# Residual convolution, group normalisation and a four-layer Fourier operator over images

A Trainium2 kernel in raw Bass, and a series of changes to it. Each change is traced through the code, then its result is given.

For each image the sync engine loads `x`, the vector engine normalises it, and 8 chunks of `col` patches feed two chained convolution matmuls whose result plus `x` is stored in `x1_d`. A normalised copy goes through `x1n_d` into the lift matmuls, and then through four layers, each made of a row transform, a column transform, mode mixing, an inverse transform and a mixing matmul. A last loop of `NFC` = 11 trips splits rows of `hmem` into float32r operands through `z3`, runs `fc1` and `fc2`, and adds the residual `xr` into `ob`, which the gpsimd queue stores. `arena`, `s1` and `hmem` are reused by successive stages. Ordering between engines and DMAs comes from counting semaphores; after setup their thresholds grow with the image, layer or trip, and some of them begin with a head start such as `HEAD_TM` = 6.

## The inputs

The reference program's inputs, by name, type and shape:

~~~text
x: float32 [32, 8, 256, 256]
L0_conv_W1: float32 [71, 32]
L0_conv_b1: float32 [32]
L0_conv_W2: float32 [32, 8]
L0_conv_b2: float32 [8]
L1_conv_fc0_w: float32 [4, 10, 4]
L1_conv_fc0_b: float32 [40]
L1_conv_w_w: float32 [4, 4, 10, 10]
L1_conv_w_b: float32 [4, 40]
L1_conv_sp_w1: float32 [4, 4, 10, 10, 12, 12, 2]
L1_conv_sp_w2: float32 [4, 4, 10, 10, 12, 12, 2]
L1_conv_betas: float32 [4, 4]
L1_conv_fc1_w: float32 [4, 128, 10]
L1_conv_fc1_b: float32 [512]
L1_conv_fc2_w: float32 [4, 2, 128]
L1_conv_fc2_b: float32 [8]
~~~

## The kernel

This version passes the check below.

~~~python
from contextlib import ExitStack
import numpy as np
import concourse.bass as bass
from concourse import mybir
from concourse.alu_op_type import AluOpType as ALU
F32 = mybir.dt.float32
F32R = mybir.dt.float32r
ACT = mybir.ActivationFunctionType
AXIS = mybir.AxisListType
C, H, W = 8, 256, 256
HID = 32
G, SC, WID = 4, 2, 10
CH = G * WID
LAYERS = 4
KX, KY = 24, 12
FF = 128
PIX = H * W
ROW2 = 2 * W
PAD = W + 2
NBLK, BROWS, BSTEP = 3, 88, 84
PAIRS = BROWS // 2
BPIX = BROWS * W
CHUNKS = 8
XGRP = 11
FCH = 4
NFC = PAIRS // FCH
EPS = 1e-5
SHRINK = 1.1
def fourier_tables():
    kx = np.concatenate([np.arange(KX // 2), np.arange(-KX // 2, 0)])
    ky = np.arange(KY)
    row = 2 * np.pi / H * np.outer(np.arange(H), kx)
    col = 2 * np.pi / W * np.outer(np.arange(W), ky)
    fwd_row = np.concatenate([np.cos(row), -np.sin(row)], 1).reshape(2, 128, 2 * KX).transpose(1, 0, 2)
    c, s = np.cos(col), np.sin(col)
    from_re = np.concatenate([np.stack([c, s], -1).reshape(W, -1), np.stack([-s, c], -1).reshape(W, -1)], 1)
    from_im = np.concatenate([np.stack([s, -c], -1).reshape(W, -1), np.stack([c, s], -1).reshape(W, -1)], 1)
    fwd_col = np.stack([from_re, from_im], 1).reshape(2, 128, 2, 4 * KY).transpose(1, 0, 2, 3)
    inv_row = np.zeros((128, 2, H))
    for g in range(G):
        inv_row[32 * g:32 * g + KX, 0] = np.cos(row).T
        inv_row[32 * g:32 * g + KX, 1] = np.sin(row).T
    weight = np.where(ky == 0, 1.0, 2.0)[:, None] / (H * W)
    inv_col = np.zeros((32 * NBLK, W))
    for k in range(NBLK):
        inv_col[32 * k:32 * k + KY] = weight * c.T
        inv_col[32 * k + KY:32 * k + 2 * KY] = -weight * s.T
    f = lambda a: np.ascontiguousarray(a, np.float32)
    return f(fwd_row), f(fwd_col), f(inv_row), f(inv_col)
def grid_rows():
    gx = np.linspace(0.0, 1.0, H, dtype=np.float32)
    gy = np.linspace(0.0, 1.0, W, dtype=np.float32)
    rows = [np.repeat(gx[BSTEP * k:BSTEP * k + BROWS], W) for k in range(NBLK)]
    return np.stack([*rows, np.tile(gy, BROWS)]).astype(np.float32)
def group_mean():
    g = (np.arange(128) % C) // SC
    return np.where(g[:, None] == g[None], G / 128.0, 0.0).astype(np.float32)
def split_signs():
    s = np.zeros((3 * CH, 3), np.float32)
    s[CH:2 * CH, 0] = 1.0
    s[2 * CH:, 1] = -1.0
    s[:CH, 2] = -1.0
    s[CH:, 2] = 1.0
    return s
def program(nc, nb, x, conv1_w, conv1_b, conv2_w, conv2_b, lift_w, lift_b, mix_w, mix_b, spec_w, betas, fc1_w, fc1_b,
          fc2_w, fc2_b, fwd_row, fwd_col, inv_row, inv_col, grid, gmean, signs, out):
    with ExitStack() as ctx:
        def sb(name, shape, dt=F32):
            return ctx.enter_context(nc.sbuf_tensor(name, shape, dt))
        def sem(name):
            return ctx.enter_context(nc.semaphore(name))
        zpad = nc.dram_tensor("zpad", [C, H + 2, PAD], F32, kind="Internal")
        x1_d = nc.dram_tensor("x1_d", [C, H, W], F32, kind="Internal")
        x1n_d = nc.dram_tensor("x1n_d", [C, H, W], F32, kind="Internal")
        h_d = nc.dram_tensor("h_d", [CH, H, W], F32, kind="Internal")
        hmem = sb("hmem", [128, BPIX])
        h = hmem[0:NBLK * CH, :]
        xt = hmem[:, 0:4096]
        x1t = hmem[:, 4096:8192]
        zt = hmem[:, 8192:12288]
        col = [hmem[:, 12288 + 4096 * n:16384 + 4096 * n] for n in range(2)]
        hid = [hmem[:, 20480 + 512 * n:20992 + 512 * n] for n in range(2)]
        arena = sb("arena", [128, 6144])
        xc = arena[0:28, 0:XGRP * ROW2]
        himg = [arena[:, 2560 * n:2560 * n + 2560] for n in range(2)]
        prod = arena[:, 0:2400]
        s1 = sb("s1", [128, 2 * 2 * WID * 128])
        s1v = s1[:, :].rearrange("p (h r c m) -> p h r c m", h=2, r=2, c=WID)
        z3 = [arena[0:3 * CH, 2048 * n:2048 * n + 2048] for n in range(3)]
        fsb = arena[:, 2400:2880].rearrange("p (c f) -> p c f", c=WID)
        act = [s1[:, 1024 * n:1024 * n + 1024] for n in range(2)]
        high = s1[0:3 * CH, 2048:3072]
        xr = s1[0:96, 3072:3584]
        ob = s1[0:96, 3584:4096]
        split = [sb(f"split{n}", [3 * CH, 1024], F32R) for n in range(2)]
        gst = sb("gst", [32 * NBLK, BROWS * NBLK * CH])
        gstv = gst[:, :].rearrange("p (y c) -> p y c", c=NBLK * CH)
        wspec = sb("wspec", [128, WID * WID * 2 * KY])
        c1w = sb("c1w", [128, 64]); c1b = sb("c1b", [128, 1]); c2w = sb("c2w", [128, 32]); c2b = sb("c2b", [128, 1])
        liftw = sb("liftw", [28, NBLK * CH]); hb = sb("hb", [NBLK * CH, 1 + LAYERS])
        mixw = sb("mixw", [NBLK * CH, LAYERS, NBLK * CH])
        mixl = sb("mixl", [NBLK * CH, NBLK * CH])
        layb = sb("layb", [NBLK * CH, 2])
        power = sb("power", [128, 1])
        idle = sb("idle", [128, 1])
        beta = sb("beta", [128, 12]); sp = sb("sp", [128, 12]); spt = sb("spt", [128, 12]); rsp = sb("rsp", [128, 12])
        fscale = sb("fscale", [128, LAYERS])
        f1w = sb("f1w", [3 * CH, G * FF], F32R); f1b = sb("f1b", [128, G])
        f2w = sb("f2w", [128, G, FCH, 32]); f2b = sb("f2b", [128, 1])
        fwdr = sb("fwdr", [128, 2, 2 * KX]); fwdc = sb("fwdc", [128, 2, 2, 4 * KY])
        invr = sb("invr", [128, 2, H]); invc = sb("invc", [32 * NBLK, W])
        gm = sb("gm", [128, 128]); sg = sb("sg", [3 * CH, 3])
        stats = sb("stats", [128, CHUNKS, 6]); mv = sb("mv", [128, 8])
        ot = sb("ot", [128, 2, 12, 32])
        PS = ctx.enter_context(nc.psum_tensor("PS", [128, 8, 512], F32))
        gnps = PS[:, 7, :]
        s_w = sem("weights_loaded"); s_set = sem("setup_vector"); s_sact = sem("setup_scalar")
        s_zero = sem("border_zeroed")
        s_x = sem("x_loaded"); s_stin = sem("stats_in"); s_stps = sem("stats_summed"); s_var = sem("variance")
        s_rstd = sem("rstd"); s_z = sem("z_ready"); s_zst = sem("z_stored")
        s_col = [sem("col0_loaded"), sem("col1_loaded")]
        s_mm1 = sem("conv1_done"); s_relu = sem("relu_done"); s_mm2 = sem("conv2_done"); s_x1 = sem("x1_chunk")
        s_x1st = sem("x1_stored"); s_xc = sem("lift_input")
        s_row = sem("rows_summed"); s_hrow = sem("rows_ready"); s_hst = sem("h_stored")
        s_himg = [sem("image0_loaded"), sem("image1_loaded")]; s_wsp = sem("spectral_weights")
        s_st1 = sem("row_transform"); s_s1ev = sem("row_transform_kept"); s_st2 = sem("column_transform")
        s_ot = sem("modes_mixed"); s_g = sem("inverse_rows"); s_gA = sem("inverse_rows_kept_scalar")
        s_gD = sem("inverse_rows_kept_vector")
        s_T = [sem(f"z3_{k}_loaded") for k in range(3)]
        s_tm = sem("operand_split"); s_fc1 = sem("fc1_done"); s_silu = sem("silu_done"); s_fc2 = sem("fc2_done")
        s_xr = sem("residual_loaded"); s_fo = sem("result_ready"); s_out = sem("result_stored")
        HEAD, HEAD_MM1, HEAD_TM = 8, 4, 6
        OUT_PER = NFC * NBLK * 16
        consts = [(c1w[:, :], conv1_w), (c1b[:, :], conv1_b), (c2w[:, :], conv2_w), (c2b[:, :], conv2_b),
                  (liftw[:, :], lift_w), (hb[:, 0:1], lift_b), (hb[:, 1:1 + LAYERS], mix_b), (mixw[:, :, :], mix_w),
                  (beta[:, :], betas), (arena[0:3 * CH, 0:G * FF], fc1_w), (f1b[:, :], fc1_b), (f2w[:, :, :, :], fc2_w),
                  (f2b[:, :], fc2_b), (fwdr[:, :, :], fwd_row), (fwdc[:, :, :, :], fwd_col), (invr[:, :, :], inv_row),
                  (invc[:, :], inv_col), (gm[:, :], gmean), (sg[:, :], signs)]
        raw1 = arena[0:3 * CH, 0:G * FF]
        half1 = arena[0:3 * CH, G * FF:2 * G * FF]
        SETUP_V = 4
        def inverse_parts(n):
            parts = []
            for slot in (n, n + 2):
                for k in range(NBLK):
                    y = BSTEP * k
                    src = PS[32 * slot:32 * slot + 2 * KY, 0:4, :].rearrange("p g (s y) -> p g s y", s=2)
                    dst = gstv[32 * k:32 * k + 2 * KY, :, CH * k:CH * k + CH].rearrange("p y (g o) -> p g o y", g=G)
                    parts.append((dst[:, :, slot:slot + 5:4, :], src[:, :, :, y:y + BROWS]))
                    if slot < 2:
                        parts.append((dst[:, :, 8 + slot, :], PS[32 * slot:32 * slot + 2 * KY, 4:8, y:y + BROWS]))
            return parts
        GP = [len(inverse_parts(n)) for n in range(2)]
        block = ctx.enter_context(nc.Block())
        def pieces(dram, img, m):
            return [bass.AP(dram, img + half * 128 * W + m * ROW2, [[PIX, C], [16 * W, CHUNKS], [1, ROW2]])
                    for half in range(2)]
        @block.sync
        def _(sp_):
            for dst, src in consts:
                sp_.dma_start(dst, src).then_inc(s_w, 16)
            sp_.wait_ge(s_set, 1)
            sp_.dma_start(bass.AP(zpad, 0, [[5547, 96], [1, 5547]]), gst[:, 0:5547]).then_inc(s_zero, 16)
            sp_.wait_ge(s_zero, 16)
            with sp_.Fori(0, nb) as i:
                sp_.wait_ge(s_out, i * OUT_PER)
                for m in range(8):
                    for half, src in enumerate(pieces(x, i * (C * PIX), m)):
                        p = 16 * m + 8 * half
                        sp_.dma_start(xt[p:p + 8, :].rearrange("p (a b) -> p a b", a=CHUNKS), src).then_inc(s_x, 16)
                sp_.wait_ge(s_z, i * 2 + 1)
                for m in range(8):
                    for half in range(2):
                        p = 16 * m + 8 * half
                        for r in range(2):
                            y = 128 * half + 2 * m + r
                            dst = bass.AP(zpad, (y + 1) * PAD + 1, [[(H + 2) * PAD, C], [16 * PAD, CHUNKS], [1, W]])
                            src = zt[p:p + 8, :].rearrange("p (a b) -> p a b", a=CHUNKS)[:, :, r * W:r * W + W]
                            sp_.dma_start(dst, src).then_inc(s_zst, 16)
                with sp_.Fori(0, CHUNKS // 2) as j:
                    for par in range(2):
                        if par == 0:
                            sp_.wait_ge(s_zst, (i + 1) * 512)
                        sp_.wait_ge(s_mm1, i * 32 + (j * 2 + par) * 4)
                        for half in range(2):
                            for dy in range(3):
                                for dx in (0, 2) if dy == 1 else (0, 1, 2):
                                    tap = 3 * dy + dx - (3 * dy + dx > 4)
                                    p = 64 * half + tap * C
                                    at = (j * 2 + par) * (16 * PAD) + (128 * half + dy) * PAD + dx
                                    sp_.dma_start(
                                        col[par][p:p + 8, :].rearrange("p (a b) -> p a b", b=W),
                                        bass.AP(zpad, at, [[(H + 2) * PAD, C], [PAD, 16], [1, W]]),
                                    ).then_inc(s_col[par], 16)
                sp_.wait_ge(s_x1, i * 8 + 8)
                for m in range(8):
                    for half, dst in enumerate(pieces(x1_d, 0, m)):
                        p = 16 * m + 8 * half
                        sp_.dma_start(dst, x1t[p:p + 8, :].rearrange("p (a b) -> p a b", a=CHUNKS)).then_inc(s_x1st, 16)
                sp_.wait_ge(s_z, i * 2 + 2)
                for m in range(8):
                    for half, dst in enumerate(pieces(x1n_d, 0, m)):
                        p = 16 * m + 8 * half
                        sp_.dma_start(dst, zt[p:p + 8, :].rearrange("p (a b) -> p a b", a=CHUNKS)).then_inc(s_x1st, 16)
                with sp_.Fori(0, PAIRS // XGRP) as j:
                    sp_.wait_ge(s_x1st, (i + 1) * 512)
                    sp_.wait_ge(s_row, i * 220 + j * XGRP)
                    for k in range(NBLK):
                        sp_.dma_start(xc[8 * k:8 * k + 8, :],
                                      bass.AP(x1n_d, j * (XGRP * ROW2) + k * BSTEP * W, [[PIX, C], [1, XGRP * ROW2]])
                                      ).then_inc(s_xc, 16)
                    sp_.dma_start(xc[24:28, :], grid[:, bass.ds(j * (XGRP * ROW2), XGRP * ROW2)]).then_inc(s_xc, 16)
                with sp_.Fori(0, LAYERS) as l:
                    sp_.wait_ge(s_ot, i * 4 + l)
                    sp_.dma_start(wspec[:, :], spec_w[bass.ds(l, 1), :, :].rearrange("a p n -> (a p) n")).then_inc(s_wsp, 16)
                    for q in range(PAIRS // XGRP):
                        sp_.wait_ge(s_hrow, i * 220 + l * 44 + XGRP * (q + 1))
                        for k in range(NBLK):
                            y0 = 2 * XGRP * q
                            n = min(2 * XGRP, (BSTEP if k < NBLK - 1 else BROWS) - y0)
                            sp_.dma_start(bass.AP(h_d, (BSTEP * k + y0) * W, [[PIX, CH], [1, n * W]]),
                                          hmem[CH * k:CH * k + CH, y0 * W:(y0 + n) * W]).then_inc(s_hst, 16)
                    sp_.wait_ge(s_hst, (i * 4 + l + 1) * 192)
                    for c in range(8):
                        if c >= 2:
                            sp_.wait_ge(s_st1, (i * 4 + l) * 8 + (c - 1))
                        for t in range(2):
                            sp_.dma_start(himg[c % 2].rearrange("p (t c x) -> p t c x", t=2, c=5)[:, t],
                                          bass.AP(h_d, 5 * c * PIX + t * 128 * W, [[W, 128], [PIX, 5], [1, W]])
                                          ).then_inc(s_himg[c % 2], 16)
                with sp_.Fori(0, NFC) as c:
                    sp_.wait_ge(s_hrow, i * 220 + 220)
                    for k in range(NBLK):
                        sp_.wait_ge(s_tm, i * 66 + c * 6 + (2 * k + 2))
                        for r in range(3):
                            sp_.dma_start(z3[k][CH * r:CH * r + CH, :],
                                          hmem[CH * k:CH * k + CH, bass.ds(c * (FCH * ROW2), FCH * ROW2)]
                                          ).then_inc(s_T[k], 16)
            sp_.wait_ge(s_out, nb * OUT_PER)
        @block.tensor
        def _(pe):
            pe.wait_ge(s_w, 16 * len(consts))
            pe.wait_ge(s_set, SETUP_V)
            pe.sem_inc(s_fc1, HEAD)
            pe.sem_inc(s_mm1, HEAD_MM1)
            with pe.Fori(0, nb) as i:
                def group_sums(n):
                    for r in range(2):
                        pe.wait_ge(s_stin, i * 4 + 2 * n + r + 1)
                        nc.tensor.matmul(gnps[:, r:r + 1], gm[:, :], mv[:, 3 * r:3 * r + 1],
                                         start=True, stop=True).then_inc(s_stps, 1)
                group_sums(0)
                with pe.Fori(0, CHUNKS // 2) as j:
                    for par in range(2):
                        chunk = i * 8 + j * 2 + par
                        pe.wait_ge(s_col[par], (i * 4 + j + 1) * 256)
                        def second(q):
                            pe.wait_ge(s_relu, chunk * 4 + q + 1)
                            if q == 0:
                                pe.wait_ge(s_x1, chunk)
                            mm = nc.tensor.matmul(PS[32 * q:32 * q + 32, 2, :], c2w[:, :], hid[q % 2],
                                                  start=True, stop=True, tile_position=(0, 32 * q))
                            if q == 3:
                                mm.then_inc(s_mm2, 1)
                        for q in range(4):
                            for u in range(2):
                                mm = nc.tensor.matmul(PS[64 * u:64 * u + 64, q % 2, :], c1w[:, :],
                                                      col[par][:, (2 * q + u) * ROW2:(2 * q + u + 1) * ROW2],
                                                      start=True, stop=True, tile_position=(0, 64 * u))
                            mm.then_inc(s_mm1, 1)
                            if q:
                                second(q - 1)
                        second(3)
                group_sums(1)
                with pe.Fori(0, PAIRS // XGRP) as j:
                    pe.wait_ge(s_xc, (i * 4 + j + 1) * 64)
                    for p in range(XGRP):
                        pe.wait_ge(s_hrow, i * 220 + j * XGRP + max(p - 3, 0))
                        mm = nc.tensor.matmul(PS[0:NBLK * CH, p % 4, :], liftw[:, :], xc[:, p * ROW2:(p + 1) * ROW2],
                                              start=True, stop=True).then_inc(s_row, 1)
                with pe.Fori(0, LAYERS) as l:
                    lay = i * 4 + l
                    for c in range(8):
                        pe.wait_ge(s_himg[c % 2], lay * 128 + (c // 2 + 1) * 32)
                        if c >= 2:
                            pe.wait_ge(s_s1ev, lay * 16 + 2 * (c - 1))
                        im = himg[c % 2].rearrange("p (t c x) -> p t c x", t=2, c=5)
                        for ch in range(5):
                            for xh in range(2):
                                at = (xh * 5 + ch) * 48
                                for t in range(2):
                                    mm = nc.tensor.matmul(PS[:, 4 + c % 2, at:at + 48], im[:, t, ch, 128 * xh:128 * xh + 128],
                                                          fwdr[:, t, :], start=t == 0, stop=t == 1)
                        mm.then_inc(s_st1, 1)
                    pe.wait_ge(s_s1ev, lay * 16 + 16)
                    for ch in range(WID):
                        n = 0
                        for xh in range(2):
                            for r in range(2):
                                mm = nc.tensor.matmul(PS[:, 6, ch * 48:ch * 48 + 48], s1v[:, xh, r, ch, :],
                                                      fwdc[:, xh, r, :], start=n == 0, stop=n == 3)
                                n += 1
                    mm.then_inc(s_st2, 1)
                    pe.wait_ge(s_ot, lay + 1)
                    for g in range(G):
                        for s in (2, 0, 1):
                            bank, at = (4 + g, 0) if s == 2 else (g, 256 * s)
                            for cs in range(2):
                                mm = nc.tensor.matmul(PS[:, bank, at:at + 256],
                                                      ot[32 * g:32 * g + 32, cs, 4 * s:4 * s + 4, :].rearrange("p a b -> p (a b)"),
                                                      invr[32 * g:32 * g + 32, cs, :], start=cs == 0, stop=cs == 1,
                                                      tile_position=(32 * g, 0))
                    mm.then_inc(s_g, 1)
                    pe.wait_ge(s_gA, lay * GP[0] + GP[0])
                    pe.wait_ge(s_gD, lay * GP[1] + GP[1])
                    for p in range(PAIRS):
                        if p >= 4:
                            pe.wait_ge(s_hrow, i * 220 + l * 44 + 44 + p - 3)
                        nc.tensor.matmul(PS[0:NBLK * CH, p % 4, :], mixl[:, :], h[:, p * ROW2:(p + 1) * ROW2],
                                         start=True, stop=True)
                        for r in range(2):
                            mm = nc.tensor.matmul(PS[0:NBLK * CH, p % 4, r * W:r * W + W], gstv[:, 2 * p + r, :], invc[:, :],
                                                  start=False, stop=True, skip_group_check=True)
                        mm.then_inc(s_row, 1)
                with pe.Fori(0, NFC) as c:
                    step = HEAD + (i * NFC + c) * 24
                    def fc2(s):
                        u, g = divmod(s, G)
                        k, half = divmod(u, 2)
                        pe.wait_ge(s_silu, (i * NFC + c) * 24 + s + 1)
                        if s == 0:
                            pe.wait_ge(s_fo, i * NFC + c)
                        for p in range(2):
                            mm = nc.tensor.matmul(PS[32 * k:32 * k + 32, 6, :], f2w[:, g, 2 * half + p, :],
                                                  act[s % 2][:, p * 512:p * 512 + 512],
                                                  start=g == 0 and half == 0 and p == 0, stop=g == 3 and half == 1 and p == 1,
                                                  tile_position=(0, 32 * k))
                        if s == 23:
                            mm.then_inc(s_fc2, 1)
                    for s in range(24):
                        u, g = divmod(s, G)
                        if g == 0:
                            pe.wait_ge(s_tm, i * 66 + c * 6 + (u + 1 + HEAD_TM))
                        for p in range(2):
                            mm = nc.tensor.matmul(PS[:, 2 * (s % 3) + p, :], f1w[:, g * FF:g * FF + FF],
                                                  split[u % 2][:, p * 512:p * 512 + 512], start=True, stop=True)
                        mm.then_inc(s_fc1, 1)
                        if s:
                            fc2(s - 1)
                    fc2(23)
        @block.scalar
        def _(act_):
            act_.wait_ge(s_w, 16 * len(consts))
            act_.wait_ge(s_set, 2)
            nc.scalar.activation(rsp[:, :], spt[:, :], ACT.Exp).then_inc(s_sact, 1)
            act_.wait_ge(s_set, 3)
            nc.scalar.activation(spt[:, :], sp[:, :], ACT.Ln).then_inc(s_sact, 1)
            act_.wait_ge(s_set, SETUP_V)
            def rows(lead, pass_, bias, scale, func, group=PAIRS):
                for p in range(PAIRS):
                    act_.wait_ge(s_row, lead + pass_ * 44 + p + 1)
                    bank = (p % group) % 4
                    nc.scalar.activation(h[:, p * ROW2:(p + 1) * ROW2], PS[0:NBLK * CH, bank, :], func,
                                         bias=bias, scale=scale).then_inc(s_hrow, 1)
            def transforms(lay):
                for c in range(8):
                    act_.wait_ge(s_st1, lay * 8 + (c + 1))
                    if c == 0:
                        act_.wait_ge(s_st2, lay)
                    o = 5 * (c % 2)
                    for xh in range(2):
                        src = PS[:, 4 + c % 2, xh * 240:xh * 240 + 240].rearrange("p (c r k) -> p c r k", c=5, r=2)
                        for r in range(2):
                            e = nc.scalar.activation(s1v[:, xh, r, o:o + 5, 32 * (c // 2):32 * (c // 2) + KX],
                                                     src[:, :, r, :], ACT.Identity)
                            if r:
                                e.then_inc(s_s1ev, 1)
                act_.wait_ge(s_g, lay + 1)
                for e in inverse_parts(0):
                    nc.scalar.activation(*e, ACT.Identity).then_inc(s_gA, 1)
            with act_.Fori(0, nb) as i:
                with act_.Fori(0, CHUNKS // 2) as j:
                    for n in range(8):
                        act_.wait_ge(s_mm1, i * 32 + j * 8 + (n + 1 + HEAD_MM1))
                        nc.scalar.activation(hid[n % 2], PS[:, n % 2, :], ACT.Relu, bias=c1b[:, 0:1]).then_inc(s_relu, 1)
                rows(i * 220, 0, hb[:, 0:1], 1.0, ACT.Identity, XGRP)
                with act_.Fori(0, LAYERS - 1) as l:
                    transforms(i * 4 + l)
                    rows(i * 220, l + 1, layb[:, 0:1], layb[:, 1:2], ACT.Silu)
                transforms(i * 4 + (LAYERS - 1))
                rows(i * 220, LAYERS, hb[:, LAYERS:LAYERS + 1], 1.0, ACT.Identity)
                with act_.Fori(0, NFC) as c:
                    for s in range(24):
                        g = s % G
                        act_.wait_ge(s_fc1, i * (24 * NFC) + c * 24 + (s + 1 + HEAD))
                        pair = 2 * (s % 3)
                        nc.scalar.activation(act[s % 2], PS[:, pair:pair + 2, :].rearrange("p a b -> p (a b)"), ACT.Silu,
                                             bias=f1b[:, g:g + 1], scale=sp[:, 8 + g:9 + g]).then_inc(s_silu, 1)
        @block.vector
        def _(dve):
            V = nc.vector
            dve.sem_inc(s_tm, HEAD_TM)
            V.memset(gst[:, :], 0.0)
            V.memset(s1[:, :], 0.0)
            V.memset(ot[:, :, :, :], 0.0)
            V.memset(power[:, :], -0.5)
            V.drain().then_inc(s_set, 1)
            dve.wait_ge(s_w, 16 * len(consts))
            V.tensor_scalar(sp[:, :], beta[:, :], -1.0, None, ALU.mult)
            V.drain()
            V.tensor_tensor(spt[:, :], beta[:, :], sp[:, :], ALU.min)
            V.drain().then_inc(s_set, 1)
            dve.wait_ge(s_sact, 1)
            V.tensor_scalar(sp[:, :], rsp[:, :], 1.0, None, ALU.add)
            V.drain().then_inc(s_set, 1)
            dve.wait_ge(s_sact, 2)
            V.tensor_scalar(sp[:, :], beta[:, :], 0.0, None, ALU.max)
            V.drain()
            V.tensor_tensor(sp[:, :], sp[:, :], spt[:, :], ALU.add)
            V.drain()
            V.tensor_scalar(sp[:, :], sp[:, :], 1e-20, SHRINK, ALU.max, ALU.mult)
            V.drain()
            V.reciprocal(rsp[:, :], sp[:, :])
            V.tensor_scalar(sp[:, :], sp[:, :], 1.0 / SHRINK, None, ALU.mult)
            V.drain()
            V.memset(fscale[:, 0:1], 1.0)
            V.tensor_copy(fscale[:, 1:LAYERS], rsp[:, 4:7])
            for l in range(LAYERS - 1):
                V.tensor_scalar(hb[:, l + 1:l + 2], hb[:, l + 1:l + 2], sp[0:NBLK * CH, l:l + 1], None, ALU.mult)
                V.tensor_scalar(mixw[:, l + 1, :], mixw[:, l + 1, :], rsp[0:NBLK * CH, l:l + 1], None, ALU.mult)
            for g in range(G):
                V.tensor_scalar(f1b[:, g:g + 1], f1b[:, g:g + 1], sp[:, 8 + g:9 + g], None, ALU.mult)
                V.tensor_scalar(f2w[:, g].rearrange("p a b -> p (a b)"), f2w[:, g].rearrange("p a b -> p (a b)"),
                                rsp[:, 8 + g:9 + g], None, ALU.mult)
            V.tensor_copy(half1.bitcast(F32R), raw1)
            V.drain()
            V.tensor_scalar(raw1, raw1, sg[:, 1:2], None, ALU.mult)
            V.drain()
            V.scalar_tensor_tensor(f1w[:, :], half1, sg[:, 2:3], raw1, ALU.mult, ALU.add)
            V.drain().then_inc(s_set, SETUP_V - 3)
            def normalise(t, n, i):
                V.bn_aggr(mv[:, 0:2], stats[:, :, :].rearrange("p a b -> p (a b)"))
                V.drain().then_inc(s_stin, 1)
                dve.wait_ge(s_stps, i * 4 + 2 * n + 1)
                V.tensor_copy(mv[:, 2:3], gnps[:, 0:1])
                V.drain()
                V.tensor_tensor(mv[:, 4:5], mv[:, 0:1], mv[:, 2:3], ALU.subtract)
                V.drain()
                V.tensor_tensor(mv[:, 5:6], mv[:, 4:5], mv[:, 4:5], ALU.mult)
                V.drain()
                V.tensor_tensor(mv[:, 3:4], mv[:, 5:6], mv[:, 1:2], ALU.add)
                V.drain().then_inc(s_stin, 1)
                dve.wait_ge(s_stps, i * 4 + 2 * n + 2)
                V.tensor_scalar(mv[:, 6:7], gnps[:, 1:2], EPS, None, ALU.add).then_inc(s_var, 1)
                dve.wait_ge(s_rstd, i * 2 + n + 1)
                V.tensor_scalar(zt, t, mv[:, 2:3], mv[:, 7:8], ALU.subtract, ALU.mult).then_inc(s_z, 1)
            def operand(i, c, k):
                dve.wait_ge(s_T[k], i * (NFC * 48) + c * 48 + 48)
                for half in range(2):
                    u = 2 * k + half
                    z = z3[k][:, half * 1024:half * 1024 + 1024]
                    dve.wait_ge(s_fc1, i * (24 * NFC) + c * 24 + (4 * u - 4 + HEAD))
                    V.tensor_copy(high.bitcast(F32R), z)
                    V.drain()
                    V.scalar_tensor_tensor(split[half][:, :], z, sg[:, 0:1], high, ALU.mult, ALU.subtract)
                    V.drain().then_inc(s_tm, 1)
            with dve.Fori(0, nb) as i:
                dve.wait_ge(s_x, i * 256 + 256)
                for c in range(CHUNKS):
                    V.bn_stats(stats[:, c, :], xt[:, c * 512:c * 512 + 512])
                V.drain()
                normalise(xt, 0, i)
                with dve.Fori(0, CHUNKS) as c:
                    dve.wait_ge(s_mm2, i * 8 + c + 1)
                    V.scalar_tensor_tensor(x1t[:, bass.ds(c * 512, 512)], PS[:, 2, :], c2b[:, 0:1],
                                           xt[:, bass.ds(c * 512, 512)], ALU.add, ALU.add)
                    V.drain().then_inc(s_x1, 1)
                dve.wait_ge(s_zst, i * 512 + 512)
                for c in range(CHUNKS):
                    V.bn_stats(stats[:, c, :], x1t[:, c * 512:c * 512 + 512])
                V.drain()
                normalise(x1t, 1, i)
                with dve.Fori(0, LAYERS) as l:
                    lay = i * 4 + l
                    dve.wait_ge(s_st2, lay + 1)
                    V.tensor_copy(mixl[:, :], mixw[:, bass.ds(l, 1), :].rearrange("p a b -> p (a b)"))
                    V.tensor_copy(layb[:, 0:1], hb[:, bass.ds(l + 1, 1)])
                    V.tensor_copy(layb[:, 1:2], sp[0:NBLK * CH, bass.ds(l, 1)])
                    V.tensor_scalar(fsb.rearrange("p a b -> p (a b)"), PS[:, 6, 0:480], fscale[:, bass.ds(l, 1)], None, ALU.mult)
                    V.drain()
                    dve.wait_ge(s_wsp, lay * 16 + 16)
                    for r in range(2):
                        f = fsb[:, :, 24 * r:24 * r + 24].unsqueeze(2).to_broadcast([128, WID, WID, 24])
                        V.tensor_tensor(prod.rearrange("p (i o f) -> p i o f", i=WID, o=WID),
                                        wspec[:, :].rearrange("p (i o f) -> p i o f", i=WID, o=WID), f, ALU.mult)
                        V.drain()
                        V.tensor_reduce(ot[:, 0, 0:WID, KY * r:KY * r + KY],
                                        prod.rearrange("p (i o k r) -> p o k i r", i=WID, o=WID, r=2), AXIS.XY, ALU.add)
                        V.drain()
                    V.tensor_scalar(ot[:, 1, 0:WID, 0:KY], ot[:, 0, 0:WID, KY:2 * KY], -1.0, None, ALU.mult)
                    V.tensor_copy(ot[:, 1, 0:WID, KY:2 * KY], ot[:, 0, 0:WID, 0:KY])
                    V.drain().then_inc(s_ot, 1)
                    dve.wait_ge(s_g, lay + 1)
                    for dst, src in inverse_parts(1):
                        V.tensor_copy(dst, src).then_inc(s_gD, 1)
                with dve.Fori(0, NFC) as c:
                    for k in range(NBLK):
                        operand(i, c, k)
                    dve.wait_ge(s_fc2, i * NFC + c + 1)
                    dve.wait_ge(s_xr, i * (NFC * 48) + c * 48 + 48)
                    dve.wait_ge(s_out, i * OUT_PER + c * 48)
                    V.scalar_tensor_tensor(ob, PS[0:96, 6, :], f2b[0:96, 0:1], xr, ALU.add, ALU.add).then_inc(s_fo, 1)
        @block.gpsimd
        def _(pool):
            with pool.Fori(0, nb) as i:
                for n in range(2):
                    pool.wait_ge(s_var, i * 2 + n + 1)
                    nc.gpsimd.tensor_tensor(mv[:, 7:8], mv[:, 6:7], power[:, :], ALU.pow).then_inc(s_rstd, 1)
                with pool.Fori(0, NFC) as c:
                    pool.wait_ge(s_hrow, i * 220 + 220)
                    for k in range(NBLK):
                        pool.dma_start(xr[32 * k:32 * k + 32, :],
                                       bass.AP(x1_d, c * (FCH * ROW2) + k * BSTEP * W, [[ROW2, FCH], [PIX, C], [1, ROW2]])
                                       ).then_inc(s_xr, 16)
                    pool.wait_ge(s_fo, i * NFC + c + 1)
                    nc.gpsimd.tensor_tensor(idle[:, :], power[:, :], power[:, :], ALU.add)
                    pool.drain()
                    for k in range(NBLK):
                        pool.dma_start(bass.AP(out, i * (C * PIX) + c * (FCH * ROW2) + k * BSTEP * W,
                                               [[ROW2, FCH], [PIX, C], [1, ROW2]]), ob[32 * k:32 * k + 32, :]
                                       ).then_inc(s_out, 16)
            pool.wait_ge(s_out, nb * OUT_PER)
def layouts(x, L0_conv_W1, L0_conv_b1, L0_conv_W2, L0_conv_b2, L1_conv_fc0_w, L1_conv_fc0_b, L1_conv_w_w, L1_conv_w_b,
            L1_conv_sp_w1, L1_conv_sp_w2, L1_conv_betas, L1_conv_fc1_w, L1_conv_fc1_b, L1_conv_fc2_w, L1_conv_fc2_b):
    w1, w2, b1, b2 = (np.asarray(a) for a in (L0_conv_W1, L0_conv_W2, L0_conv_b1, L0_conv_b2))
    conv1_w = np.zeros((2, 8, C, 2, HID), np.float32)
    for tap in range(9):
        if tap != 4:
            for c in range(C):
                if c * 9 + tap < 9 * C - 1:
                    for half in range(2):
                        conv1_w[half, tap - (tap > 4), c, half] = w1[c * 9 + tap]
    conv2_w = np.zeros((4, HID, 4, C), np.float32)
    for n in range(4):
        conv2_w[n, :, n] = w2
    fc0, ww = np.asarray(L1_conv_fc0_w), np.asarray(L1_conv_w_w)
    lift_w = np.zeros((28, NBLK, G, WID), np.float32)
    mix_w = np.zeros((NBLK, G, WID, LAYERS, NBLK, G, WID), np.float32)
    for k in range(NBLK):
        for g in range(G):
            for n in range(SC):
                lift_w[C * k + SC * g + n, k, g] = fc0[g, :, n]
            lift_w[C * NBLK + k, k, g] = fc0[g, :, SC]
            lift_w[C * NBLK + NBLK, k, g] = fc0[g, :, SC + 1]
            mix_w[k, g, :, :, k, g, :] = ww[:, g].transpose(2, 0, 1)
    spec = np.concatenate([np.asarray(L1_conv_sp_w1), np.asarray(L1_conv_sp_w2)], 4)
    spec_w = np.zeros((LAYERS, G, 32, WID * WID * 2 * KY), np.float32)
    spec_w[:, :, :KX] = spec.transpose(0, 1, 4, 2, 3, 5, 6).reshape(LAYERS, G, KX, -1)
    be = np.asarray(L1_conv_betas)
    betas = np.zeros((128, 12), np.float32)
    betas[:NBLK * CH, 0:4] = np.tile(np.repeat(be, WID, axis=1), (1, NBLK)).T
    betas[:, 4:8] = np.repeat(be, 32, axis=1).T
    betas[:, 8:12] = be[3][None]
    f1, f2 = np.asarray(L1_conv_fc1_w), np.asarray(L1_conv_fc2_w)
    fc1_w = np.zeros((3, G, WID, G, FF), np.float32)
    fc2_w = np.zeros((FF, G, FCH, FCH, G, SC), np.float32)
    for g in range(G):
        fc1_w[:, g, :, g, :] = f1[g].T[None]
        for n in range(FCH):
            fc2_w[:, g, n, n, g, :] = f2[g].T
    fwd_row, fwd_col, inv_row, inv_col = fourier_tables()
    return {
        "x": np.asarray(x), "conv1_w": conv1_w.reshape(128, 64), "conv1_b": np.tile(b1, 4)[:, None],
        "conv2_w": conv2_w.reshape(128, 32), "conv2_b": np.tile(b2, 16)[:, None],
        "lift_w": lift_w.reshape(28, NBLK * CH), "lift_b": np.tile(np.asarray(L1_conv_fc0_b), NBLK)[:, None],
        "mix_w": mix_w.reshape(NBLK * CH, LAYERS, NBLK * CH), "mix_b": np.tile(np.asarray(L1_conv_w_b), (1, NBLK)).T,
        "spec_w": spec_w.reshape(LAYERS, 128, -1), "betas": betas, "fc1_w": fc1_w.reshape(3 * CH, G * FF),
        "fc1_b": np.asarray(L1_conv_fc1_b).reshape(G, FF).T, "fc2_w": fc2_w.reshape(FF, G, FCH, 32),
        "fc2_b": np.tile(np.asarray(L1_conv_fc2_b), 16)[:, None], "fwd_row": fwd_row, "fwd_col": fwd_col,
        "inv_row": inv_row, "inv_col": inv_col, "grid": grid_rows(), "gmean": group_mean(), "signs": split_signs(),
    }
def kernel(**inputs):
    import concourse.bacc as bacc
    from concourse.bass_utils import run_bass_kernel_spmd
    arrays = {f"in_{k}": np.ascontiguousarray(v) for k, v in layouts(**inputs).items()}
    nc = bacc.Bacc("TRN2", target_bir_lowering=False, num_devices=1)
    args = {k[3:]: nc.dram_tensor(k, a.shape, mybir.dt.from_np(a.dtype), kind="ExternalInput")
            for k, a in arrays.items()}
    nb = arrays["in_x"].shape[0]
    out = nc.dram_tensor("out_x", arrays["in_x"].shape, F32, kind="ExternalOutput")
    ins = {k: v if k in ("x",) else v.ap() for k, v in args.items()}
    program(nc, nb, out=out, **ins)
    r = run_bass_kernel_spmd(nc, [arrays], core_ids=[0])
    return r.results[0]["out_x"]
~~~

## The check

Each version is built for the chip and then run in the instruction-level simulator with its race detector on. The run must end, and the outputs must be finite and agree with the reference within bounds. A version can fail by a data race (a PSUM bank conflict among them), a semaphore race, a deadlock, NaN or inf, wrong values, a read of memory that it has not written, or a refusal by the build. The simulator fills memory that was never written with NaN and refuses most reads of bytes that still belong to an earlier tile.

## Change 1, to the kernel above

~~~diff
--- before.py
+++ after.py
@@ -516,15 +516,13 @@
                 for n in range(2):
                     pool.wait_ge(s_var, i * 2 + n + 1)
                     nc.gpsimd.tensor_tensor(mv[:, 7:8], mv[:, 6:7], power[:, :], ALU.pow).then_inc(s_rstd, 1)
+                pool.wait_ge(s_hrow, i * 220 + 220)
                 with pool.Fori(0, NFC) as c:
-                    pool.wait_ge(s_hrow, i * 220 + 220)
                     for k in range(NBLK):
                         pool.dma_start(xr[32 * k:32 * k + 32, :],
                                        bass.AP(x1_d, c * (FCH * ROW2) + k * BSTEP * W, [[ROW2, FCH], [PIX, C], [1, ROW2]])
                                        ).then_inc(s_xr, 16)
                     pool.wait_ge(s_fo, i * NFC + c + 1)
-                    nc.gpsimd.tensor_tensor(idle[:, :], power[:, :], power[:, :], ALU.add)
-                    pool.drain()
                     for k in range(NBLK):
                         pool.dma_start(bass.AP(out, i * (C * PIX) + c * (FCH * ROW2) + k * BSTEP * W,
                                                [[ROW2, FCH], [PIX, C], [1, ROW2]]), ob[32 * k:32 * k + 32, :]
~~~

The change hoists the gpsimd `s_hrow` wait above the `NFC` loop and deletes the `idle` addition and the drain that precede the output stores. Two things are to be checked: whether the `s_fo` wait alone orders the vector write of `ob` before the DMAs that read it, and whether the single `s_hrow` wait keeps every `xr` load clear of earlier uses of `s1`.

`V.scalar_tensor_tensor(ob, ...)` carries `.then_inc(s_fo, 1)`, and `pool.wait_ge(s_fo, i * NFC + c + 1)` stands directly before the three stores. The Trainium skill, page "PSUM — Partial Sum Buffer", says that an increment attached to an engine instruction fires on its completion, so `ob` is whole when the stores are issued. The next write of `ob` waits for `s_out` at `i * OUT_PER + c * 48`, which is 3 stores of 16 for each earlier trip. The deleted addition touched only `idle` and read `power`, so neither side of this order ran through it.

`xr` is columns 3072 to 3583 of `s1`, which the column matmuls read as `s1v`. The last of them raises `s_st2`; the vector engine waits for that before raising `s_ot`, the mixing matmuls wait for `s_ot`, and their `s_row` releases the rows that bring `s_hrow` to `i * 220 + 220`. The threshold does not depend on `c`, and the count only rises, so one wait serves all 11 trips. Between trips, passing `s_fo` proves that the vector read of the previous `xr` is over.

Verdict: it passes the check.

Result: the version passed the check.

## Change 2, to the kernel above

~~~diff
--- before.py
+++ after.py
@@ -177,10 +177,9 @@
                             dst = bass.AP(zpad, (y + 1) * PAD + 1, [[(H + 2) * PAD, C], [16 * PAD, CHUNKS], [1, W]])
                             src = zt[p:p + 8, :].rearrange("p (a b) -> p a b", a=CHUNKS)[:, :, r * W:r * W + W]
                             sp_.dma_start(dst, src).then_inc(s_zst, 16)
+                sp_.wait_ge(s_zst, (i + 1) * 512)
                 with sp_.Fori(0, CHUNKS // 2) as j:
                     for par in range(2):
-                        if par == 0:
-                            sp_.wait_ge(s_zst, (i + 1) * 512)
                         sp_.wait_ge(s_mm1, i * 32 + (j * 2 + par) * 4)
                         for half in range(2):
                             for dy in range(3):
@@ -202,8 +201,8 @@
                     for half, dst in enumerate(pieces(x1n_d, 0, m)):
                         p = 16 * m + 8 * half
                         sp_.dma_start(dst, zt[p:p + 8, :].rearrange("p (a b) -> p a b", a=CHUNKS)).then_inc(s_x1st, 16)
+                sp_.wait_ge(s_x1st, (i + 1) * 512)
                 with sp_.Fori(0, PAIRS // XGRP) as j:
-                    sp_.wait_ge(s_x1st, (i + 1) * 512)
                     sp_.wait_ge(s_row, i * 220 + j * XGRP)
                     for k in range(NBLK):
                         sp_.dma_start(xc[8 * k:8 * k + 8, :],
~~~

The change moves the sync engine's `s_zst` wait ahead of the `col` load loop and its `s_x1st` wait ahead of the `xc` load loop, so each runs once per image. Two things are to be checked: whether every `col` load reads `zpad` only after all its stores have landed, and whether every `xc` load reads `x1n_d` only after all its stores have landed.

The `zpad` stores of one image number 8 values of `m`, 2 halves and 2 rows, which is 32 DMAs adding 16 each, or 512 on `s_zst`. The moved line waits for `(i + 1) * 512`, the total of every store issued up to that point, so it passes only when each has posted its full 16. It stands after the store loop and before `with sp_.Fori(0, CHUNKS // 2) as j:`. All 8 chunks of `col` loads come behind it on the sync engine, and the count never falls, so a second look on later trips would add nothing. Reuse of `col[par]` is still guarded by the `s_mm1` wait for each chunk.

The `x1_d` and `x1n_d` stores are 16 each, again 32 DMAs and 512 on `s_x1st`. The wait for `(i + 1) * 512` follows the last `x1n_d` store and precedes the loop of 4 `xc` trips. Each trip's three reads of `x1n_d` therefore follow all the stores. Reuse of `xc` is still guarded by `s_row` at `i * 220 + j * XGRP`.

Verdict: it passes the check.

Result: the version passed the check.

## Change 3, on top of change 2

~~~diff
--- before.py
+++ after.py
@@ -180,7 +180,6 @@
                 sp_.wait_ge(s_zst, (i + 1) * 512)
                 with sp_.Fori(0, CHUNKS // 2) as j:
                     for par in range(2):
-                        sp_.wait_ge(s_mm1, i * 32 + (j * 2 + par) * 4)
                         for half in range(2):
                             for dy in range(3):
                                 for dx in (0, 2) if dy == 1 else (0, 1, 2):
@@ -191,6 +190,7 @@
                                         col[par][p:p + 8, :].rearrange("p (a b) -> p a b", b=W),
                                         bass.AP(zpad, at, [[(H + 2) * PAD, C], [PAD, 16], [1, W]]),
                                     ).then_inc(s_col[par], 16)
+                        sp_.wait_ge(s_mm1, i * 32 + (j * 2 + par) * 4)
                 sp_.wait_ge(s_x1, i * 8 + 8)
                 for m in range(8):
                     for half, dst in enumerate(pieces(x1_d, 0, m)):
@@ -201,8 +201,8 @@
                     for half, dst in enumerate(pieces(x1n_d, 0, m)):
                         p = 16 * m + 8 * half
                         sp_.dma_start(dst, zt[p:p + 8, :].rearrange("p (a b) -> p a b", a=CHUNKS)).then_inc(s_x1st, 16)
-                sp_.wait_ge(s_x1st, (i + 1) * 512)
                 with sp_.Fori(0, PAIRS // XGRP) as j:
+                    sp_.wait_ge(s_x1st, (i + 1) * 512)
                     sp_.wait_ge(s_row, i * 220 + j * XGRP)
                     for k in range(NBLK):
                         sp_.dma_start(xc[8 * k:8 * k + 8, :],
~~~

The change moves the `s_mm1` wait from before each chunk's `col` loads to after them, with its threshold unchanged, and returns the `s_x1st` wait to the `xc` loop. Two things are to be checked: whether each `col[par]` load starts only after the matmuls on the chunk two earlier have finished, and whether all `x1n_d` stores have landed before any `xc` load reads them.

`s_mm1` begins at `HEAD_MM1` = 4 and the tensor engine adds 4 per chunk, so chunk n's matmuls are done when the count is 32i + 4n + 8. Chunk n loads `col[n % 2]`, last read by chunk n − 2, so that buffer is free at 32i + 4n. The wait with this value now follows chunk n's loads. What precedes them is the wait of chunk n − 1, for 32i + 4n − 4, one chunk short.

In image 0 the waits after chunks 0 and 1 ask for 0 and 4, and the head start alone meets both. The sync engine then issues chunk 2's loads into `col[0]`, columns 12288 onward of `hmem`, with no conv1 matmul required to have finished. Chunk 0's first matmul reads the first 512 of those columns as its moving operand. The load's write and that read are unordered, which is a race on `hmem`.

The other place holds: `s_x1st` reaches `(i + 1) * 512` only with all 32 stores landed, and each `xc` trip waits for it before loading.

Verdict: it fails with a data race.

Result: the version failed with a data race.

~~~text
RaceCondition: Single-core race (core 0)
WRITE(hmem) without proper synchronization with prior op READ(hmem) which is PE instruction #3, but this WRITE is only synchronized with PE instructions through #2. The current op is SDMA packets on HWDGE queue of SP (qSPDynamicHW) engines 0,1,2,3,4,5,6,7 (#100 on engine 0).
Prior Instruction I-636 :  PE Matmult wait:S[col0_loaded]>=R[PE_tmp_633] out=[dt.float32@PS_set:[[4096, 64], [1, 512]]] in=[dt.float32@hmem_set+12288:[[22528, 128], [1, 512]], dt.float32@c1w_set:[[64, 128], [1, 64]]] start_tensor_calc=True stop_tensor_calc=True tile_size=(128, 64) tile_position=(0, 0) 
[cut]
~~~

## Change 4, to the kernel above

~~~diff
--- before.py
+++ after.py
@@ -524,7 +524,6 @@
                                        ).then_inc(s_xr, 16)
                     pool.wait_ge(s_fo, i * NFC + c + 1)
                     nc.gpsimd.tensor_tensor(idle[:, :], power[:, :], power[:, :], ALU.add)
-                    pool.drain()
                     for k in range(NBLK):
                         pool.dma_start(bass.AP(out, i * (C * PIX) + c * (FCH * ROW2) + k * BSTEP * W,
                                                [[ROW2, FCH], [PIX, C], [1, ROW2]]), ob[32 * k:32 * k + 32, :]
~~~

The change deletes the gpsimd drain between the addition into `idle` and the DMAs that store `ob` to `out`. Two things are to be checked: whether the `s_fo` wait by itself orders the vector write of `ob` before those DMAs read it, and whether the additions into `idle` can stay in flight without conflicting with any other access.

The vector instruction that writes `ob` carries `.then_inc(s_fo, 1)`, and `pool.wait_ge(s_fo, i * NFC + c + 1)` precedes the stores of trip `c`. The next write of `ob` waits for `s_out` at `i * OUT_PER + c * 48`, three stores of 16 per trip. Both directions of `ob` are ordered without the drain.

Each of the 11 trips also runs `nc.gpsimd.tensor_tensor(idle[:, :], power[:, :], power[:, :], ALU.add)`, which carries no `.then_inc`. Between the additions of trips 0 and 1 the gpsimd engine issues three stores and three `xr` loads, repeats the `s_hrow` wait that trip 0 has already passed, and waits for `s_fo` at 2. That value rests on `s_fc2`, on `s_xr` at 96 and on `s_out` at 48, which report the second fully connected stage and DMAs, not the addition.

The Trainium skill, page "GPSIMD Engine Reference", says that a Pool instruction's completion gates what waits on its semaphore and does not hold back the next Pool instruction. Trip 1 therefore writes `idle` with trip 0's write unordered before it. A chip would not be harmed, since `power` is −0.5 and both additions store −1.0.

Verdict: it fails with a data race.

Result: the version failed with a data race.

~~~text
RaceCondition: Single-core race (core 0)
WRITE(idle) without proper synchronization with prior op WRITE(idle) which is Pool instruction #11, but this WRITE is only synchronized with Pool instructions through #7.
Prior Instruction I-2723 :  PL TensorTensor wait:S[result_ready]>=R[Pool_tmp_2720] out=[dt.float32@idle_set:[[1, 128], [1, 1]]] in=[dt.float32@power_set:[[1, 128], [1, 1]], dt.float32@power_set:[[1, 128], [1, 1]]] op=AluOpType.add 
Current Instruction I-2723 :  PL TensorTensor wait:S[result_ready]>=R[Pool_tmp_2720] out=[dt.float32@idle_set:[[1, 128], [1, 1]]] in=[dt.float32@power_set:[[1, 128], [1, 1]], dt.float32@power_set:[[1, 128], [1, 1]]] op=AluOpType.add 
~~~

## Change 5, on top of change 1

~~~diff
--- before.py
+++ after.py
@@ -484,8 +484,6 @@
                     lay = i * 4 + l
                     dve.wait_ge(s_st2, lay + 1)
                     V.tensor_copy(mixl[:, :], mixw[:, bass.ds(l, 1), :].rearrange("p a b -> p (a b)"))
-                    V.tensor_copy(layb[:, 0:1], hb[:, bass.ds(l + 1, 1)])
-                    V.tensor_copy(layb[:, 1:2], sp[0:NBLK * CH, bass.ds(l, 1)])
                     V.tensor_scalar(fsb.rearrange("p a b -> p (a b)"), PS[:, 6, 0:480], fscale[:, bass.ds(l, 1)], None, ALU.mult)
                     V.drain()
                     dve.wait_ge(s_wsp, lay * 16 + 16)
~~~

The change deletes the two per-layer vector copies that fill `layb` from `hb` and `sp`, leaving the copy into `mixl` and the scaling into `fsb`. Two things are to be checked: whether `mixl` is complete before the tensor engine's mixing matmuls read it, and whether `layb` holds the current layer's bias and scale when `rows` reads it for `Silu`.

`mixl` is written by `V.tensor_copy(mixl[:, :], ...)` at the head of the layer. A `V.drain()` follows the scaling into `fsb`, and the layer's mode mixing ends in `V.drain().then_inc(s_ot, 1)`. The tensor engine passes `pe.wait_ge(s_ot, lay + 1)` before the inverse-row matmuls and the 44 mixing matmuls that read `mixl`. That place holds.

`layb` is allocated as 120 partitions by 2 columns. The deleted lines were its two writers: column 0 from `hb`, column 1 from `sp`. The scalar engine still calls `rows(i * 220, l + 1, layb[:, 0:1], layb[:, 1:2], ACT.Silu)` in three layers of each image. The lift pass takes `hb[:, 0:1]` with scale 1.0, so it runs without `layb`.

In image 0, `l` = 0, after `transforms`, row 0 waits for `s_row` at 45, which is 44 lift matmuls and the last matmul of the first mixing pair. That count arrives normally. The activation then takes its bias from `layb[:, 0:1]` and its scale from `layb[:, 1:2]`, bytes that were never written, and the simulator refuses the read.

Verdict: it reads memory that it has not written, or goes out of bounds.

Result: the version read memory that it had not written, or went out of bounds.

~~~text
RuntimeError: Attempt to read data for sbuf tensor layb (id: 21) accessed memory that's uninitialized
~~~

## Change 6, to the kernel above

~~~diff
--- before.py
+++ after.py
@@ -222,8 +222,7 @@
                                           hmem[CH * k:CH * k + CH, y0 * W:(y0 + n) * W]).then_inc(s_hst, 16)
                     sp_.wait_ge(s_hst, (i * 4 + l + 1) * 192)
                     for c in range(8):
-                        if c >= 2:
-                            sp_.wait_ge(s_st1, (i * 4 + l) * 8 + (c - 1))
+                        sp_.wait_ge(s_st1, (i * 4 + l) * 8 + c)
                         for t in range(2):
                             sp_.dma_start(himg[c % 2].rearrange("p (t c x) -> p t c x", t=2, c=5)[:, t],
                                           bass.AP(h_d, 5 * c * PIX + t * 128 * W, [[W, 128], [PIX, 5], [1, W]])
~~~

The change makes the sync engine wait on `s_st1` before every image's `himg` loads, with a threshold one higher than the conditional wait it replaces. Two things are to be checked: whether the tensor engine can always reach each awaited `s_st1` count using only images already loaded, and whether the first loads of each layer find both `himg` buffers free of earlier readers.

The tensor engine adds one to `s_st1` per transformed image, 8 per layer. Before image c the sync engine now waits for `(i * 4 + l) * 8 + c`, which needs images 0 to c − 1. The loads of those images were issued in earlier passes of the same loop. Their transforms also wait on `s_s1ev`, at most `2 * (c - 2)` into the layer for image c − 1; the scalar engine supplies that from images up to c − 3. No awaited count depends on an image not yet requested, so there is no circle.

At `c` = 0 the threshold is 8 per completed layer, so images 6 and 7 of the layer before, the last readers of the two `himg` buffers, are done. The same columns of `arena` also held `xc`, or `prod` and `fsb`. The unchanged wait for `s_hst` at `(i * 4 + l + 1) * 192` covers stores that follow all 44 `s_hrow` counts of the pass. Those follow the lift matmuls that read `xc`, or mixing matmuls that waited for `s_ot`. From `c` = 2 on, the count includes image c − 2, the buffer's previous occupant.

Verdict: it passes the check.

Result: the version passed the check.
